# A change to a kernel

A Trainium2 kernel in raw Bass. Each change is traced through the code before it is run; then its result is given, and at the end why.

## The inputs

The reference program's inputs, by name, type and shape:

~~~text
x: float32 [1250, 768]
src: int32 [40000]
dst: int32 [40000]
L0_gnn_W1: float32 [768, 1024]
L0_gnn_a_src1: float32 [4, 256]
L0_gnn_a_dst1: float32 [4, 256]
L0_gnn_b1: float32 [1024]
L0_gnn_g1: float32 [1024]
L0_gnn_be1: float32 [1024]
L0_gnn_Wr1: float32 [768, 1024]
L0_gnn_br1: float32 [1024]
L0_gnn_W2: float32 [1024, 768]
L0_gnn_a_src2: float32 [1, 768]
L0_gnn_a_dst2: float32 [1, 768]
L0_gnn_b2: float32 [768]
L0_gnn_g2: float32 [768]
L0_gnn_be2: float32 [768]
L0_gnn_Wr2: float32 [1024, 768]
L0_gnn_br2: float32 [768]
L0_ffn_W1: float32 [8, 768, 384]
L0_ffn_b1: float32 [8, 384]
L0_ffn_W2: float32 [8, 384, 768]
L0_ffn_b2: float32 [8, 768]
L0_ffn_Wr: float32 [768, 8]
L0_ffn_br: float32 [8]
~~~

## The kernel

This version passes the check below. Parts that the changes do not touch are left out, as marked.

~~~python
from contextlib import ExitStack
import numpy as np
import concourse.bass as bass
from concourse import mybir
F32 = mybir.dt.float32
BF16 = mybir.dt.bfloat16
I32 = mybir.dt.int32
U32 = mybir.dt.uint32
I16 = mybir.dt.int16
U16 = mybir.dt.uint16
ALU = mybir.AluOpType
ACT = mybir.ActivationFunctionType
AX = mybir.AxisListType.X
ds = bass.ds
N, D = 1250, 768
TP, NT = 125, 10
H, HC = 4, 256
C1 = H * HC
NE = 40000
EG, CG, EK = 80, 4, 125
NCH = EG * CG
GC = 15
WD, NW = 50, 25
WIN = (1, 2, 2, 3, 3, 3, 3, 3, 3, 2)
KD, K1 = D // 128, C1 // 128
X2 = 2 * D
E, FI = 8, 384
KF = FI // 128
CAP = 1280
XR = D + 1 + E
NONE = 1 << 20
NEG = -1.0e30
EPS = 1e-5
SLOPE = 0.2
MAGIC = 12582912.0
CHUNKS = [(0, 4), (4, 4), (8, 2)]
XW = HC + 1
D2 = D // 2
DW = D2 + 1
HN = N // 2
HT = NT // 2
PASSES = 2 * H
EBUF = 4
LM = (5 * 512, 2 * 512)
LM2 = (4 * 512, 0)
RB2 = (3, 7)
RR2 = (0, 1, 2, 4, 5)
PAIR = ((0, 1), (2, 4), (5, 6))
ROUTE = (9, 18, 26, 34, 43, 51, 60, 69, 78)
class Chain:
    def __init__(self, eng, sem):
        self.eng, self.sem, self.base, self.n = eng, sem, 0, 0
    def link(self, ins):
        self.n += 1
        ins.then_inc(self.sem, 1)
        self.eng.wait_ge(self.sem, self.base + self.n)
    def enter(self, trip, per):
        self.kept = self.base + self.n
        self.per = per
        self.base, self.n = self.kept + trip * per, 0
    def leave(self, passes):
        assert self.n == self.per, (self.n, self.per)
        self.base, self.n = self.kept + passes * self.per, 0
def gnn_ffn(nc, x, src, dst, W1, a_src1, a_dst1, b1, g1, be1, Wr1, br1, W2, a_src2, a_dst2, b2, g2, be2, Wr2,
            br2, F1, fb1, F2, fb2, Fr, fbr, out):
    res1_d = nc.dram_tensor("res1_d", (NT, TP, C1), F32, kind="Internal").ap()
    xr_d = nc.dram_tensor("xr_d", (NT, TP, D), F32, kind="Internal").ap()
    adm_d = nc.dram_tensor("adm_d", (2, H, NT, TP), F32, kind="Internal").ap()
    xs_d = nc.dram_tensor("xs_d", (E * CAP, XR), F32, kind="Internal").ap()
    out_t = out.rearrange("(t p) d -> t p d", p=TP)
    with ExitStack() as ctx:
        def region(name, words):
            return ctx.enter_context(nc.sbuf_tensor(name, [128, words], F32))
        def sem(name):
            return ctx.enter_context(nc.semaphore(name))
        RX = region("RX", NT * D)
        RW1 = region("RW1", KD * 2 * C1)
        RC = region("RC", NT * N // 2)
        RW2X = region("RW2X", K1 * X2 + NT * H * XW)
        RW2 = RW2X[:, 0:K1 * X2]
        RXL = RW2X[:, K1 * X2:K1 * X2 + NT * H * XW]
        RB = region("RB", 3 * C1 + 16)
        RK = region("RK", 1324)
        def carver(reg):
            at = [0]
            def take(words, rows=128):
                v = reg[0:rows, at[0]:at[0] + words]
                at[0] += words
                assert at[0] <= reg.shape[1], (at[0], reg.shape)
                return v
            return take
        def r3(v, a):
            return v.rearrange("p (a b) -> p a b", a=a)
        k = carver(RK)
        ident = k(128)
        upper = k(TP, TP)
        identb = k(63).bitcast(BF16)[0:TP, 0:TP]
        negib = k(63).bitcast(BF16)[0:TP, 0:TP]
        ones = k(TP)
# ... lines 100 to 118 left out
        base8 = k(8, TP)
# ... lines 120 to 122 left out
        ohs = k(8, TP)
        acum = k(8, TP)
        posn = k(8, TP)
        jnk8 = k(8, TP)
        posf = k(2, TP)
        fbr_bc = k(8, TP)
# ... lines 129 to 131 left out
        lgk = r3(k(2 * 8, TP), 2)
        tok = k(NT, TP).bitcast(I32)
        wr_sb = r3(k(KD * E), KD)
# ... lines 135 to 200 left out
        xfr = [c(XR, TP), RB[0:TP, 3 * D:3 * D + XR]]
# ... lines 202 to 205 left out
        WE = KD * FI + KF * D
        WRING = 4
# ... lines 208 to 224 left out
        xfT = r3(d(KD * TP), KD)
# ... lines 226 to 235 left out
        TR = 4
# ... lines 237 to 243 left out
        PSA = ctx.enter_context(nc.psum_tensor("PSA", [128, 8 * 512], F32))
        ps = [PSA[:, i * 512:(i + 1) * 512] for i in range(8)]
# ... lines 246 to 331 left out
        row2_done = sem("row2_done")
        norm2_done = sem("norm2_done")
        xr_loaded = [sem(f"xr_loaded{i}") for i in range(2)]
        x1_ready = sem("x1_ready")
        x1_stored = [sem(f"x1_stored{i}") for i in range(2)]
        xf_ready = sem("xf_ready")
        xf_turned = sem("xf_turned")
        xf_kept = sem("xf_kept")
        router_done = sem("router_done")
        top_ready = sem("top_ready")
        rank_done = sem("rank_done")
        pos_ready = sem("pos_ready")
        rows_sent = sem("rows_sent")
        count_done = sem("count_done")
        slots_ready = sem("slots_ready")
        w_in = [sem(f"w_in{i}") for i in range(E)]
        w_ready = sem("w_ready")
        ld_fb = sem("ld_fb")
        xs_loaded = sem("xs_loaded")
        xs_turned = sem("xs_turned")
        xs_kept = sem("xs_kept")
        mm1_done = sem("mm1_done")
        h_added = sem("h_added")
        h_ready = sem("h_ready")
        h_turned = sem("h_turned")
# ... lines 357 to 369 left out
        def step_wait(eng, i):
            p, m = divmod(i, NT)
            if m == NT - 1:
                eng.wait_ge(tile_done, HT * (p + 1))
            else:
                eng.wait_ge(row_step, (NT - 1) * p + m + 1)
        def rows(eng, o, i, s):
            eng.dma_start(o[0:112], i[0:112]).then_inc(s, 16)
            eng.dma_start(o[112:TP], i[112:TP]).then_inc(s, 16)
        @block.sync
        def _(sp):
# ... lines 381 to 391 left out
            def zero_rows(rows_d, i):
                sp.dma_start(rows_d.rearrange("(p a) d -> p a d", p=128)[:, 8 * i:8 * i + 8, :],
                             zrow[:, None, :].to_broadcast([128, 8, XR])).then_inc(xs_zeroed, 16)
# ... lines 395 to 405 left out
            for h in range(1, H):
                for half in range(2):
                    sp.dma_start(rrow[h].rearrange("p (e q d) -> p e q d", e=2, q=2)[:, half],
                                 adm_d[:, h].rearrange("q t d -> q (t d)")[None, :, half * HN:(half + 1) * HN]
                                 .to_broadcast([TP, 2, HN])).then_inc(rrow_loaded[h], 16)
            sp.dma_start(wr_sb, Fr.rearrange("(k p) e -> p k e", p=128)).then_inc(ld_wr, 16)
            sp.dma_start(fbr_bc, fbr[None, :].to_broadcast([TP, E])).then_inc(ld_wr, 16)
            sp.dma_start(off2, be2[None, :].to_broadcast([TP, D])).then_inc(ld_off, 16)
            sp.wait_ge(tile_done, HT * 2)
            sp.dma_start(w2s, W2.rearrange("(k p) c -> p k c", p=128)).then_inc(ld_w2, 16)
            sp.wait_ge(xs_zeroed, NT * 16)
            for m, w in enumerate((b1, g1, be1)):
                sp.dma_start(bia[:, m, :], w[None, :].to_broadcast([TP, C1])).then_inc(ld_bias, 16)
            sp.wait_ge(tile_done, HT * 6)
            sp.dma_start(br1_bc, br1[None, :].to_broadcast([TP, C1])).then_inc(ld_br1, 16)
            rows(sp, rsb, res1_d[0], res_loaded)
            sp.wait_ge(h1_ready, 1)
            rows(sp, rsb, res1_d[1], res_loaded)
            sp.wait_ge(tile_done, HT * PASSES)
            sp.dma_start(xin, br2[None, :].to_broadcast([TP, D])).then_inc(ld_off, 16)
            for m, w in enumerate((a_src2, a_dst2)):
# ... lines 427 to 433 left out
            def store_xr(t):
                sp.wait_ge(xr_ready, t + 1)
                rows(sp, xr_d[t], stg[t % 2], xr_stored[t % 2])
            def load_x(t):
                rows(sp, xin, x_t[t], x_loaded)
# ... lines 439 to 455 left out
            def load_expert(e):
                w0 = (e % WRING) * WE
                sp.dma_start(wbuf[:, w0:w0 + KD * FI].rearrange("p (k f) -> p k f", k=KD),
                             F1[e].rearrange("(k p) f -> p k f", p=128)).then_inc(w_in[e], 16)
                sp.dma_start(wbuf[:, w0 + KD * FI:w0 + WE].rearrange("p (k f) -> p k f", k=KF),
                             F2[e].rearrange("(k p) f -> p k f", p=128)).then_inc(w_in[e], 16)
            def load_xr(t):
                rows(sp, xr[t % 2], xr_d[t], xr_loaded[t % 2])
            for i in range(2):
                sp.wait_ge(xr_stored[i], 32 * HT)
                load_xr(i)
            sp.wait_ge(res2_done, NT)
# ... lines 468 to 473 left out
                    sp.wait_ge(row2_done, NT)
                    sp.dma_start(fb1_bc.rearrange("p (e f) -> p e f", e=E),
                                 fb1[None].to_broadcast([128, E, FI])).then_inc(ld_fb, 16)
                sp.wait_ge(x1_ready, t + 1)
                rows(sp, out_t[t], xr[t % 2], x1_stored[t % 2])
                if t + 2 < NT:
                    sp.wait_ge(x1_stored[t % 2], 32 * (t // 2 + 1))
                    sp.wait_ge(xf_ready, t + 1)
                    load_xr(t + 2)
            for e in range(2):
                sp.wait_ge(w_in[e], 32)
                sp.sem_inc(w_ready, 1)
            sp.wait_ge(rows_sent, 32 * NT)
            sp.dma_start(xs, xs_d[0:128, :]).then_inc(xs_loaded, 16)
            load_expert(2)
            load_expert(3)
            sp.wait_ge(slots_ready, 1)
            for e in range(2, E):
                if e >= WRING:
                    used = sp.value_load(slot_i[0:1, 2, e - WRING:e - WRING + 1], min_val=0, max_val=27)
                    sp.wait_ge(mm2_done, used)
                    load_expert(e)
                sp.wait_ge(w_in[e], 32)
                sp.sem_inc(w_ready, 1)
            for i in range(2):
                sp.wait_ge(x1_stored[i], 32 * HT)
        @block.gpsimd
        def _(pool):
# ... lines 502 to 504 left out
            g.memset(mhalf, -0.5)
            g.memset(ones, 1.0)
            g.affine_select(out=ident, in_=ident, compare_op=ALU.not_equal, fill=1.0, base=0, pattern=[[-1, 128]],
                            channel_multiplier=1).then_inc(ident_ready, 1)
# ... lines 509 to 531 left out
            own.link(g.tensor_copy(iota8, iscr[:, 128:136]))
            own.link(g.tensor_scalar(base8, iota8, float(CAP), None, ALU.mult))
            own.link(g.memset(zrow, 0.0))
            own.link(g.iota(zrow[:, D:D + 1].bitcast(I32), pattern=[[1, 1]], base=NONE, channel_multiplier=0))
            own.link(g.iota(tok, pattern=[[TP, NT]], base=0, channel_multiplier=1))
            g.memset(acum, 0.0).then_inc(consts, 1)
            with pool.Fori(1, NT) as t:
                pool.wait_ge(var_ready, t + 1)
# ... lines 540 to 542 left out
            with pool.Fori(0, NT) as t:
                pool.wait_ge(var_ready, t + NT + 1)
                g.tensor_tensor(rstd, veps, mhalf, ALU.pow).then_inc(rstd_ready, 1)
            pool.wait_ge(tile_done, HT * PASSES)
            g.memset(xl2[:, :, 0:1, D2:DW], 1.0).then_inc(ones2_ready, 1)
            for i in range(2):
                pool.wait_ge(xr_stored[i], 32 * HT)
            own.link(g.iota(iscr2, pattern=[[1, 32]], base=0, channel_multiplier=0))
            own.link(g.tensor_copy(iota32, iscr2))
            own.link(g.memset(one8, 1.0))
            pool.wait_ge(xs_zeroed, NT * 16)
            def scatter(t):
                if t:
                    pool.wait_ge(rows_sent, 32 * t)
                pool.wait_ge(pos_ready, t + 1)
                for m in range(2):
                    g.indirect_dma_start(out=xs_d, out_offset=bass.IndirectOffsetOnAxis(ap=pos_all[:, t, m:m + 1], axis=0),
                                         in_=xfr[t % 2], in_offset=None).then_inc(rows_sent, 16)
            for t in range(NT):
                for m in range(2):
                    pool.wait_ge(var_ready, 2 * NT + 2 * t + m + 1)
                    g.tensor_tensor(rstd, veps, mhalf, ALU.pow).then_inc(rstd_ready, 1)
                if t:
                    scatter(t - 1)
            scatter(NT - 1)
            pool.wait_ge(slots_ready, 1)
            for i in range(2):
                pool.wait_ge(x1_stored[i], 32 * HT)
            def hold(i):
                g.tensor_tensor(pausep[:, i:i + 1], one8[:, 0:1], one8[:, 0:1], ALU.mult)
            def ring(n):
                return pool.snap((n % TR) * (1 + E), min_val=0, max_val=(TR - 1) * (1 + E))
            def get_rows():
                g.indirect_dma_start(out=base, out_offset=None, in_=out,
                                     in_offset=bass.IndirectOffsetOnAxis(ap=tok_g, axis=0), bounds_check=last_row,
                                     oob_is_err=False).then_inc(base_loaded, 16)
            def put_rows():
                g.indirect_dma_start(out=out, out_offset=bass.IndirectOffsetOnAxis(ap=tok_s, axis=0), in_=yb,
                                     in_offset=None, bounds_check=last_row, oob_is_err=False).then_inc(y_stored, 16)
            total = pool.value_load(slot_i[0:1, 2, 7:8], min_val=1, max_val=27)
            last_row = pool.to_reg(N - 1)
# ... lines 584 to 611 left out
        def _(dve):
            v = nc.vector
            own = Chain(dve, dve_own)
            def norm_stats(t):
                for m in range(2):
                    own.link(v.bn_stats(bst[:, m, :], xall[:, t, m * (D // 2):(m + 1) * (D // 2)]))
                v.memset(pause, 0.0)
                own.link(v.bn_aggr(mv, bst))
                v.tensor_scalar(veps, mv[:, 1:2], EPS, None, ALU.add).then_inc(var_ready, 1)
            def norm_apply(t):
                dve.wait_ge(rstd_ready, t + 1)
                if t >= 2:
                    dve.wait_ge(xt_turned, t - 1)
                v.tensor_scalar(xn[t % 2], xall[:, t, :], mv[:, 0:1], rstd, ALU.subtract, ALU.mult).then_inc(xn_ready, 1)
# ... lines 626 to 684 left out
            def wa1_part(k0, k1):
                for i in range(k0 * 2 * H, k1 * 2 * H):
                    kk, m, h = i // (2 * H), i // H % 2, i % H
                    if i >= 3:
                        dve.wait_ge(wa1_step, i - 2)
                    v.tensor_tensor_reduce(
                        out=jnk[:, i % 3, :], in0=w1s[:, kk, h * HC:(h + 1) * HC], in1=abc[:, m, h * HC:(h + 1) * HC],
                        scale=1.0, scalar=0.0, op0=ALU.mult, op1=ALU.add,
                        accum_out=wa1[:, kk, m * H + h:m * H + h + 1]).then_inc(wa1_step, 1)
            w = 0
            for t in range(NT):
# ... lines 696 to 702 left out
                if t in (1, 2):
# ... lines 704 to 708 left out
                    if t == 2:
                        dve.wait_ge(wa1_step, 2 * H * KD)
                        dve.sem_inc(wa1_ready, 1)
            dve.wait_ge(small_kept, NT)
# ... lines 713 to 731 left out
            def join(i):
                dve.wait_ge(exp_ready, i + 1)
                e = ering[:, i % EBUF]
                v.tensor_tensor(e[:, 0], e[:, 0], e[:, 1], ALU.max).then_inc(exp_joined, 1)
            def weigh(i):
                p, m = divmod(i, NT)
                dve.wait_ge(exp_joined, i + 1)
                e = ering[:, i % EBUF, 0]
                v.scalar_tensor_tensor(e, e, 2.0, cnt[:, m, (p % 2) * HN:(p % 2 + 1) * HN], ALU.min,
                                       ALU.mult).then_inc(prob_ready, 1)
            def ln_scale(t, h0, h1):
                if h0 == 0:
                    dve.wait_ge(hb_kept, HT * (PASSES - 2) + t + 1)
                    own.link(v.tensor_scalar(rden[:, t, :], hb[:, t, :, HC], 1e-16, None, ALU.add))
                    own.link(v.reciprocal(rden[:, t, :], rden[:, t, :]))
                    if t == 0:
                        dve.wait_ge(ld_bias, 48)
                    if t == 1:
                        dve.wait_ge(tile_done, HT * PASSES)
                    if t >= 2:
                        dve.wait_ge(h1_turned, 2 * (t - 1))
# ... lines 753 to 756 left out
            def ln_stats(t, m):
                own.link(v.bn_stats(bst[:, m, :], hn[t % 2][:, m * 512:(m + 1) * 512]))
                if m == 1:
                    v.memset(pause, 0.0)
                    own.link(v.bn_aggr(mv, bst))
                    v.tensor_scalar(veps, mv[:, 1:2], EPS, None, ALU.add).then_inc(var_ready, 1)
            def ln_gain(t, c0, c1):
                own.link(v.scalar_tensor_tensor(hn[t % 2][:, c0:c1], hn[t % 2][:, c0:c1], mv[:, 0:1], bia[:, 1, c0:c1],
                                                ALU.subtract, ALU.mult))
            def ln_shift(t, c0, c1):
                dve.wait_ge(rstd_ready, NT + t + 1)
                own.link(v.scalar_tensor_tensor(hn[t % 2][:, c0:c1], hn[t % 2][:, c0:c1], rstd, bia[:, 2, c0:c1],
                                                ALU.mult, ALU.add))
            def ln_relu(t, c0, c1):
                dve.wait_ge(res_loaded, 32 * (t + 1))
                own.link(v.scalar_tensor_tensor(hn[t % 2][:, c0:c1], hn[t % 2][:, c0:c1], 0.0, rsb[:, c0:c1], ALU.max, ALU.add))
            def ln_bias(t, c0, c1):
                if t == 0:
                    dve.wait_ge(ld_br1, 16)
                last = v.tensor_tensor(hn[t % 2][:, c0:c1], hn[t % 2][:, c0:c1], br1_bc[:, c0:c1], ALU.add)
                if c1 == C1:
                    last.then_inc(h1_ready, 1)
# ... lines 779 to 792 left out
            def as2(t):
                dve.wait_ge(proj_kept, 2 * t + 2)
                for m, col in enumerate((as2c, ad2c)):
                    last = v.tensor_tensor_reduce(
                        out=jas2[:, t % 2, m],
                        in0=xl2[:, t, :, 0:D2], in1=a2bc[:, m], scale=1.0, scalar=0.0, op0=ALU.mult, op1=ALU.add,
                        accum_out=col[:, t:t + 1])
                last.then_inc(as2_ready, 1)
            def res_out(t):
                dve.wait_ge(x_loaded, 32 * (t + 1))
                own.link(v.tensor_tensor(xin, xin, off2, ALU.add))
                dve.wait_ge(res2_done, t + 1)
                if t >= 2:
                    dve.wait_ge(xr_stored[t % 2], 32 * (t // 2))
                for m in range(2):
                    last = v.tensor_tensor(stg[t % 2][:, m * D2:(m + 1) * D2], ps[RB2[m]][0:TP, 0:D2],
                                           xin[:, m * D2:(m + 1) * D2], ALU.add)
                last.then_inc(xr_ready, 1)
            def ln_tile(t):
                ln_scale(t, 0, H)
                ln_stats(t, 0)
                ln_stats(t, 1)
                ln_gain(t, 0, C1)
                ln_shift(t, 0, C1)
                ln_relu(t, 0, C1)
                ln_bias(t, 0, C1)
# ... lines 819 to 855 left out
            def d_stats(row):
                for m in range(2):
                    own.link(v.bn_stats(bst[:, m, :], row[:, m * D2:(m + 1) * D2]))
                v.memset(pause, 0.0)
                own.link(v.bn_aggr(mv, bst))
                v.tensor_scalar(veps, mv[:, 1:2], EPS, None, ALU.add).then_inc(var_ready, 1)
            def d_norm(t):
                b = t % 2
                c0, c1 = PAIR[t % 3]
                dve.wait_ge(row2_done, t + 1)
                own.link(v.tensor_scalar(rden2[:, b:b + 1], ps[c0][0:TP, D2:DW], 1e-16, None, ALU.add))
                own.link(v.reciprocal(rden2[:, b:b + 1], rden2[:, b:b + 1]))
                for m, c in enumerate((c0, c1)):
                    last = v.scalar_tensor_tensor(hb2[b][:, m * D2:(m + 1) * D2], ps[c][0:TP, 0:D2], rden2[:, b:b + 1],
                                                  bia2[:, 0, m * D2:(m + 1) * D2], ALU.mult, ALU.add)
                last.then_inc(norm2_done, 1)
                dve.wait_ge(norm2_done, t + 1)
                d_stats(hb2[b])
            def d_x1(t):
                b = t % 2
                own.link(v.scalar_tensor_tensor(hb2[b], hb2[b], mv[:, 0:1], bia2[:, 1, :], ALU.subtract, ALU.mult))
                dve.wait_ge(rstd_ready, 2 * NT + 2 * t + 1)
                dve.wait_ge(xr_loaded[b], 32 * (t // 2 + 1))
                v.scalar_tensor_tensor(xr[b], hb2[b], rstd, xr[b], ALU.mult, ALU.add).then_inc(x1_ready, 1)
                dve.wait_ge(x1_ready, t + 1)
                d_stats(xr[b])
            def d_xf(t):
                b = t % 2
                dve.wait_ge(rstd_ready, 2 * NT + 2 * t + 2)
                if t >= 2:
                    dve.wait_ge(rows_sent, 32 * (t - 1))
                    dve.wait_ge(xf_turned, t - 1)
                v.tensor_scalar(xfr[b][:, 0:D], xr[b], mv[:, 0:1], rstd, ALU.subtract, ALU.mult).then_inc(xf_ready, 1)
            def d_top(t):
                b = t % 2
                dve.wait_ge(router_done, t + 1)
                own.link(v.tensor_tensor(lgk[:, b, :], ps[7][0:TP, 256:264], fbr_bc, ALU.add))
                v.memset(pause, 0.0)
                own.link(v.max(mx8, lgk[:, b, :]))
                v.memset(pause, 0.0)
                own.link(v.max_index(ix8, mx8, lgk[:, b, :]))
                own.link(v.tensor_copy(ixf, ix8))
                v.tensor_scalar(oh[:, 0, :], iota8, ixf[:, 0:1], None, ALU.is_equal)
                own.link(v.tensor_scalar(oh[:, 1, :], iota8, ixf[:, 1:2], None, ALU.is_equal))
                v.tensor_tensor(ohs, oh[:, 0, :], oh[:, 1, :], ALU.add).then_inc(top_ready, 1)
                v.tensor_scalar(nmx[:, b:b + 1], mx8[:, 0:1], -1.0, None, ALU.mult).then_inc(gate_arg, 1)
            def d_pos(t):
                b = t % 2
                dve.wait_ge(rank_done, t + 1)
                own.link(v.tensor_tensor(posn, ps[7][0:TP, 272:280], base8, ALU.add))
                own.link(v.tensor_tensor(acum, acum, ohs, ALU.add))
                for m in range(2):
                    own.link(v.tensor_tensor(jnk8, oh[:, m, :], posn, ALU.mult))
                    own.link(v.tensor_reduce(posf[:, m:m + 1], jnk8, AX, ALU.add))
                dve.wait_ge(gate_exp, t + 1)
                own.link(v.reciprocal(gsum[:, b:b + 1], gsum[:, b:b + 1]))
                v.tensor_scalar(xfr[b][:, D + 1:XR], gex[:, b, :], gsum[:, b:b + 1], None, ALU.mult)
                v.tensor_copy(xfr[b][:, D:D + 1].bitcast(I32), tok[:, t:t + 1])
                v.tensor_copy(pos_all[:, t, :], posf).then_inc(pos_ready, 1)
                dve.wait_ge(pos_ready, t + 1)
            dve.wait_ge(ld_d, 32)
            dve.wait_ge(ld_wr, 32)
            for t in range(NT):
                d_norm(t)
                if t:
                    d_top(t - 1)
                d_x1(t)
                if t:
                    d_pos(t - 1)
                d_xf(t)
            d_top(NT - 1)
            d_pos(NT - 1)
            dve.wait_ge(count_done, 1)
            own.link(v.tensor_copy(cnt_f, ps[7][0:1, 0:8]))
            own.link(v.tensor_scalar(n_f, cnt_f, 1.0 / 128, 127.0 / 128 - 0.498, ALU.mult, ALU.add))
            own.link(v.tensor_scalar(n_f, n_f, MAGIC, -MAGIC, ALU.add, ALU.add))
            own.link(v.tensor_scalar(n_f, n_f, 1.0, None, ALU.max))
            own.link(v.tensor_tensor_scan(incl, one8, n_f, 0.0, ALU.mult, ALU.add))
            own.link(v.tensor_scalar(jump, n_f, -128.0, float(CAP), ALU.mult, ALU.add))
            own.link(v.tensor_tensor(past, iota32[:, :, None].to_broadcast([1, 32, E - 1]),
                                     incl[:, None, 0:E - 1].to_broadcast([1, 32, E - 1]), ALU.is_ge))
            own.link(v.tensor_tensor(hops, past, jump[:, None, 0:E - 1].to_broadcast([1, 32, E - 1]), ALU.mult))
            v.tensor_reduce(slot_f[:, 0, :], past, AX, ALU.add)
            own.link(v.tensor_reduce(slot_f[:, 1, :], hops, AX, ALU.add))
# ... lines 940 to 948 left out
            def expert(n):
                return dve.value_load(slot_i[0:1, 0, ds(n, 1)], min_val=0, max_val=E - 1)
            def add_b1(n):
                if isinstance(n, int) and n == 0:
                    e = 0
                else:
                    e = expert(n)
                dve.wait_ge(mm1_done, n + 1)
                if not (isinstance(n, int) and n == 0):
                    dve.wait_ge(h_turned, n)
                v.tensor_tensor(gb, ps[2][:, 0:FI], fb1_bc[:, ds(e * FI, FI)], ALU.add).then_inc(h_added, 1)
            def add_b2(n):
                dve.wait_ge(mm2_done, n + 1)
                dve.wait_ge(bias_ready, n + 1)
                dve.wait_ge(y_ready, n)
                for m in range(2):
                    last = v.scalar_tensor_tensor(ya[:, m * 384:(m + 1) * 384], ps[4 + m][:, 0:384], gate_now,
                                                  fb2g[:, m * 384:(m + 1) * 384], ALU.mult, ALU.add)
                last.then_inc(y_drained, 1)
                dve.wait_ge(y_drained, n + 1)
                dve.wait_ge(base_loaded, n * 16 + 16)
                dve.wait_ge(y_stored, n * 16)
                v.tensor_tensor(yb, ya, base, ALU.add).then_inc(y_ready, 1)
# ... lines 972 to 979 left out
        def _(act):
            s = nc.scalar
            def xt_keep(t):
                act.wait_ge(xt_turned, t + 1)
                s.copy(xTt[t][:, 0:4, :].rearrange("p a b -> p (a b)"), ps[6][:, 0:4 * TP]).then_inc(xt_ready, 1)
                s.copy(xTt[t][:, 4:6, :].rearrange("p a b -> p (a b)"), ps[7][:, 0:2 * TP]).then_inc(xt_ready, 1)
            def dense_keep(t, j):
                act.wait_ge(dense_done, 2 * t + j + 1)
                s.copy(xl[:, t, 2 * j:2 * j + 2, 0:HC], r3(ps[j][0:TP, :], 2)).then_inc(dense_act, 1)
            def hist_keep(w):
                act.wait_ge(hist_done, w + 1)
                s.copy(cnt[:, :, w * WD:(w + 1) * WD], r3(ps[2 + w % 2][0:TP, 0:NT * WD], NT)).then_inc(hist_kept, 1)
            def small_keep(t):
                act.wait_ge(small_done, t + 1)
                s.copy(as_ad[:, t, :], ps[5][0:TP, 400:408]).then_inc(small_kept, 1)
            xt_keep(0)
            w = 0
# ... lines 997 to 1009 left out
            def mask(t):
                if t == 0:
                    act.wait_ge(hist_kept, NW)
                else:
                    act.wait_ge(lm_done, t)
                s.activation(lmt, cnt[:, :, t * TP:(t + 1) * TP], ACT.Relu, bias=ones[0:TP, 0:1],
                             scale=-1.0).then_inc(lmt_ready, 1)
            def res_keep(n):
                t, j = divmod(n, 2)
                act.wait_ge(res1_done, n + 1)
                if t and j == 0:
                    act.wait_ge(res1_stored, 32 * t)
                s.copy(rst[:, j * 512:(j + 1) * 512], ps[j][0:TP, :]).then_inc(res1_kept, 1)
            act.wait_ge(dense_act, 2 * NT)
            mask(0)
            res_keep(0)
            res_keep(1)
            for h in range(H):
                for c, (b0, nb) in enumerate(CHUNKS):
                    i = 3 * h + c
                    act.wait_ge(asb_done, i + 1)
                    s.copy(as_bc[:, h, b0 * TP:(b0 + nb) * TP], ps[2 + i % 3][0:TP, 0:nb * TP]).then_inc(asb_kept, 1)
                if h == 0:
                    mask(1)
# ... lines 1034 to 1039 left out
            def rrow_keep(c):
                act.wait_ge(rrow_done, c + 1)
                s.copy(rrow[0][:, c * 500:(c + 1) * 500], ps[5 + c % 3][0:TP, 0:500]).then_inc(rrow_kept, 1)
            def exps(p, m):
                h, i = p // 2, p * NT + m
# ... lines 1045 to 1055 left out
            def hb_keep(p, i):
                n = HT * p + i
                act.wait_ge(tile_done, n + 1)
                s.copy(hb[:, (p % 2) * HT + i, p // 2, :], ps[n % 7][0:TP, 0:XW]).then_inc(hb_kept, 1)
            def h1_keep(t):
                for m in range(2):
                    act.wait_ge(h1_turned, 2 * t + m + 1)
                    s.copy(h1T[t % 3][:, 4 * m:4 * m + 4, :], r3(ps[5 + m][:, 0:4 * TP], 4)).then_inc(h1_kept, 1)
            def proj_keep(t):
                for m in range(2):
                    act.wait_ge(proj_done, 2 * t + m + 1)
                    s.copy(xl2[:, t, m, 0:D2], ps[m][0:TP, 0:D2]).then_inc(proj_kept, 1)
            for c in range(5):
                rrow_keep(c)
            res_keep(NT + 3)
            act.wait_ge(adm_turned, 1)
            s.copy(admT, ps[7][0:2 * H * NT, 0:TP]).then_inc(admT_ready, 1)
            for i in range(EBUF):
                exps(0, i)
# ... lines 1075 to 1093 left out
            def mask2(t):
                if t >= 2:
                    act.wait_ge(lm2_done, t - 1)
                s.activation(lmt2[:, t % 2], cnt[:, :, t * TP:(t + 1) * TP], ACT.Relu, bias=ones[0:TP, 0:1],
                             scale=-1.0).then_inc(lmt2_ready, 1)
            act.wait_ge(h1_ready, NT)
            mask2(0)
            mask2(1)
            for c, (b0, nb) in enumerate(CHUNKS):
                act.wait_ge(asb2_done, c + 1)
                s.copy(as2_bc[:, b0 * TP:(b0 + nb) * TP], ps[c][0:TP, 0:nb * TP]).then_inc(asb2_kept, 1)
            for t in range(2, NT):
                mask2(t)
            for c in range(5):
                act.wait_ge(rrow2_done, c + 1)
                s.copy(r2row[:, c * 500:(c + 1) * 500], ps[RR2[c]][0:TP, 0:500]).then_inc(rrow2_kept, 1)
            act.wait_ge(rrow2_kept, 5)
            for m in range(NT):
                if m == NT - 1:
                    act.wait_ge(res2_done, NT)
                s.activation(p2[m], r2row[:, 0:N], ACT.Exp, bias=as2c[:, m:m + 1])
                if m:
                    act.wait_ge(exp2_joined, m)
                s.activation(e2b, r2row[:, N:2 * N], ACT.Exp, bias=as2_sl[:, m:m + 1]).then_inc(exp2_ready, 1)
            for t in range(NT):
                act.wait_ge(xf_turned, t + 1)
                s.copy(xfT[:, 0:4, :], r3(ps[3][:, 0:4 * TP], 4)).then_inc(xf_kept, 1)
                s.copy(xfT[:, 4:6, :], r3(ps[7][:, 0:2 * TP], 2)).then_inc(xf_kept, 1)
                act.wait_ge(gate_arg, t + 1)
                s.activation(gex[:, t % 2, :], lgk[:, t % 2, :], ACT.Exp, bias=nmx[:, t % 2:t % 2 + 1],
                             accum_out=gsum[:, t % 2:t % 2 + 1]).then_inc(gate_exp, 1)
            def tg_at(n):
                if isinstance(n, int):
                    return (n % TR) * (1 + E)
                return act.snap((n % TR) * (1 + E), min_val=0, max_val=(TR - 1) * (1 + E))
            def xs_keep(n):
                act.wait_ge(xs_turned, n + 1)
                if not (isinstance(n, int) and n == 0):
                    act.wait_ge(mm1_done, n)
                s.copy(xsT[:, 0:4, :], r3(ps[0][:, 0:512], 4)).then_inc(xs_kept, 1)
                s.copy(xsT[:, 4:6, :], r3(ps[1][:, 0:256], 2)).then_inc(xs_kept, 1)
                at = tg_at(n)
                s.copy(tgr[:, ds(at, 1 + E)].bitcast(I32), xs[:, D:XR].bitcast(I32)).then_inc(tg_kept, 1)
            def load_xs(n):
                row = act.value_load(slot_i[0:1, 1, ds(n, 1)], min_val=0, max_val=E * CAP - 128)
                act.wait_ge(xs_turned, n)
                act.wait_ge(tg_kept, n)
                act.dma_start(xs, xs_d[ds(row, 128), :]).then_inc(xs_loaded, 16)
            def bias2(n):
                e = act.value_load(slot_i[0:1, 0, ds(n, 1)], min_val=0, max_val=E - 1)
                at = act.snap(tg_at(n) + e + 1, min_val=1, max_val=TR * (1 + E) - 1)
                if not (isinstance(n, int) and n == 0):
                    act.wait_ge(y_drained, n)
                act.wait_ge(tg_kept, n + 1)
                s.copy(gate_now, tgr[:, ds(at, 1)]).then_inc(gate_set, 1)
                act.wait_ge(gate_set, n + 1)
                s.activation(fb2g, fb2_bc[:, ds(e * D, D)], ACT.Copy, scale=gate_now).then_inc(bias_ready, 1)
            def gelu(n):
                act.wait_ge(h_added, n + 1)
                s.activation(gb, gb, ACT.Gelu).then_inc(h_ready, 1)
            def h_keep(n):
                act.wait_ge(h_turned, n + 1)
                if not (isinstance(n, int) and n == 0):
                    act.wait_ge(mm2_done, n)
                s.copy(hT, r3(ps[3][:, 0:FI], KF)).then_inc(h_kept, 1)
            xs_keep(0)
            act.wait_ge(slots_ready, 1)
# ... lines 1161 to 1176 left out
        def _(pe):
# ... lines 1178 to 1180 left out
            def turn_x(t):
                pe.wait_ge(xn_ready, t + 1)
                if t:
                    pe.wait_ge(xt_ready, 2 * t)
                for kk in range(KD):
                    last = tr(ps[6 + kk // 4][:, (kk % 4) * TP:(kk % 4 + 1) * TP], xn[t % 2][:, kk * 128:(kk + 1) * 128], idt)
                last.then_inc(xt_turned, 1)
            def dense(t, j):
                if t == 0:
                    pe.wait_ge(ld_w1[j], 16)
                else:
                    pe.wait_ge(dense_act, 2 * t - 1 + j)
                for kk in range(KD):
                    last = mm(ps[j][0:TP, :], xTt[t][:, kk, :], w1s[:, kk, j * 512:(j + 1) * 512], start=(kk == 0),
                              stop=(kk == KD - 1))
                last.then_inc(dense_done, 1)
            def small(t):
                if t == 0:
                    pe.wait_ge(wa1_ready, 1)
                else:
                    pe.wait_ge(small_kept, t)
                for kk in range(KD):
                    last = mm(ps[5][0:TP, 400:408], xTt[t][:, kk, :], wa1[:, kk, :], start=(kk == 0), stop=(kk == KD - 1))
                last.then_inc(small_done, 1)
# ... lines 1205 to 1238 left out
            mm(ps[2][0:1, 0:NW], lhc[:, 0:1], ident[0:NW, 0:NW], start=True, stop=True)
            mm(ps[2][0:1, 32:32 + NW], lhc[:, 2:3], ident[0:NW, 0:NW], start=True, stop=True).then_inc(range_rows, 1)
            w = 0
            for t in range(NT):
# ... lines 1243 to 1258 left out
            def spread(out, col):
                return mm(out, col.to_broadcast([TP, TP]), idt, start=True, stop=True)
            def mask_turn(t, lm0, src):
                for m in range(NT):
                    c0 = lm0 + m * TP
                    cut = min(TP, -c0 % 512)
                    for n0, n1 in ((0, cut), (cut, TP)):
                        if n1 > n0:
                            last = mm(PSA[0:TP, c0 + n0:c0 + n1], src[:, m, :], negib[:, n0:n1], start=True, stop=True)
                return last
            def res1(n):
                t, j = divmod(n, 2)
                if n == 0:
                    pe.wait_ge(ld_wr1, 16)
                    pe.wait_ge(dense_act, 2 * NT)
                if n >= 2:
                    pe.wait_ge(res1_kept, n - 1)
                for kk in range(KD):
                    last = mm(ps[j][0:TP, :], xTt[t][:, kk, :], wr1s[:, kk, j * 512:(j + 1) * 512], start=(kk == 0),
                              stop=(kk == KD - 1))
                last.then_inc(res1_done, 1)
# ... lines 1280 to 1304 left out
            def rrow_turn(h, c):
                bank = 5 + c % 3
                if c >= 3:
                    pe.wait_ge(rrow_kept, c - 2)
                for n in range(4):
                    half, q, i = (4 * c + n) // 10, (4 * c + n) // 5 % 2, (4 * c + n) % 5
                    last = spread(ps[bank][0:TP, n * TP:(n + 1) * TP], adm[:, q, h, half * HT + i:half * HT + i + 1])
                last.then_inc(rrow_done, 1)
            def turn_h1(t):
                pe.wait_ge(h1_ready, t + 1)
                if t:
                    pe.wait_ge(h1_kept, 2 * t)
                else:
                    pe.wait_ge(hb_kept, HT * (PASSES - 1))
                for m in range(2):
                    for q in range(4):
                        last = tr(ps[5 + m][:, q * TP:(q + 1) * TP], hn[t % 2][:, (4 * m + q) * 128:(4 * m + q + 1) * 128], idt)
                    last.then_inc(h1_turned, 1)
# ... lines 1323 to 1326 left out
            pe.wait_ge(rrow_kept, 3)
            tr(ps[7][0:2 * H * NT, 0:TP], adm.rearrange("p q h t -> p (q h t)"), idt).then_inc(adm_turned, 1)
            for n in range(NT + 4, 2 * NT):
                res1(n)
# ... lines 1331 to 1347 left out
            def proj(t):
                pe.wait_ge(h1_kept, 2 * t + 2)
                if t:
                    pe.wait_ge(proj_kept, 2 * t)
                else:
                    pe.wait_ge(hb_kept, HT * (PASSES - 1) + 2)
                for m in range(2):
                    for kk in range(K1):
                        last = mm(ps[m][0:TP, 0:D2], h1T[t % 3][:, kk, :], w2s[:, kk, m * D2:(m + 1) * D2], start=(kk == 0),
                                  stop=(kk == K1 - 1))
                    last.then_inc(proj_done, 1)
            def res2(t, i0, i1):
                if i0 == 0 and t:
                    pe.wait_ge(xr_ready, t)
                for i in range(i0, i1):
                    m, kk = divmod(i, K1)
                    if t == 0 and kk == 0:
                        pe.wait_ge(ld_wr2[m], 16)
                    last = mm(ps[RB2[m]][0:TP, 0:D2], h1T[t % 3][:, kk, :], wr2s[:, kk, m * D2:(m + 1) * D2], start=(kk == 0),
                              stop=(kk == K1 - 1))
                if i1 == 2 * K1:
                    last.then_inc(res2_done, 1)
            turn_h1(0)
            pe.wait_ge(ld_w2, 16)
            for t in range(NT):
# ... lines 1373 to 1375 left out
                if t == 1:
                    pe.wait_ge(hb_kept, HT * PASSES)
                if 1 <= t <= NT - 3:
                    res2(t - 1, 0, 2 * K1)
# ... lines 1380 to 1406 left out
            def d_row(t, m):
                pe.wait_ge(prob2_ready, m + 1)
                if m == 0 and t >= 3:
                    pe.wait_ge(norm2_done, t - 2)
                for c in range(2):
                    last = mm(ps[PAIR[t % 3][c]][0:TP, 0:DW - c], p2[m][:, t * TP:(t + 1) * TP], xl2[:, m, c, 0:DW - c],
                              start=(m == 0), stop=(m == NT - 1))
                if m == NT - 1:
                    last.then_inc(row2_done, 1)
            def d_route(t):
                pe.wait_ge(xf_ready, t + 1)
                if t == 0:
                    pe.wait_ge(xr_ready, NT)
                else:
                    pe.wait_ge(xf_kept, 2 * t)
                    pe.wait_ge(pos_ready, t)
                for kk in range(KD):
                    last = tr(ps[(3, 7)[kk // 4]][:, (kk % 4) * TP:(kk % 4 + 1) * TP], xfr[t % 2][:, kk * 128:(kk + 1) * 128],
                              idt)
                last.then_inc(xf_turned, 1)
            def d_logits(t):
                pe.wait_ge(xf_kept, 2 * t + 2)
                for kk in range(KD):
                    last = mm(ps[7][0:TP, 256:264], xfT[:, kk, :], wr_sb[:, kk, :], start=(kk == 0), stop=(kk == KD - 1))
                last.then_inc(router_done, 1)
            def d_rank(t):
                pe.wait_ge(top_ready, t + 1)
                mm(ps[7][0:TP, 272:280], upper[0:TP, :], ohs, start=True, stop=False)
                mm(ps[7][0:TP, 272:280], ones[0:TP, 0:TP], acum, start=False, stop=True).then_inc(rank_done, 1)
            pe.wait_ge(ones2_ready, 1)
            pe.wait_ge(rrow2_kept, 5)
            for m in range(NT):
                for t in range(2):
                    d_row(t, m)
            pe.wait_ge(ld_wr, 32)
            for t in range(2, NT):
                for m in range(NT):
                    d_row(t, m)
                    step = (t - 2) * NT + m
                    if step in ROUTE:
                        d_route(ROUTE.index(step))
                    if step - 2 in ROUTE:
                        d_logits(ROUTE.index(step - 2))
                    if step - 5 in ROUTE:
                        d_rank(ROUTE.index(step - 5))
            for t in (NT - 2, NT - 1):
                if t == NT - 1:
                    d_route(t)
                d_logits(t)
                d_rank(t)
            pe.wait_ge(pos_ready, NT)
            mm(ps[7][0:1, 0:8], ones[0:TP, 0:1], acum, start=True, stop=True).then_inc(count_done, 1)
            def expert(n):
                return pe.value_load(slot_i[0:1, 0, ds(n, 1)], min_val=0, max_val=E - 1)
            def xs_turn(n):
                pe.wait_ge(xs_loaded, 16 * (n + 1))
                if not (isinstance(n, int) and n == 0):
                    pe.wait_ge(xs_kept, 2 * n)
                for kk in range(KD):
                    last = tr(ps[kk // 4][:, (kk % 4) * 128:(kk % 4 + 1) * 128], xs[:, kk * 128:(kk + 1) * 128], ident)
                last.then_inc(xs_turned, 1)
            def mm1(n):
                e = 0 if isinstance(n, int) and n == 0 else expert(n)
                w0 = 0 if isinstance(n, int) and n == 0 else pe.snap((e % WRING) * WE, min_val=0, max_val=(WRING - 1) * WE)
                pe.wait_ge(w_ready, e + 1)
                pe.wait_ge(xs_kept, 2 * n + 2)
                if not (isinstance(n, int) and n == 0):
                    pe.wait_ge(h_added, n)
                for kk in range(KD):
                    last = mm(ps[2][:, 0:FI], xsT[:, kk, :], wbuf[:, ds(w0 + kk * FI, FI)], start=(kk == 0),
                              stop=(kk == KD - 1))
                last.then_inc(mm1_done, 1)
            def mm2(n):
                e = expert(n)
                w0 = pe.snap((e % WRING) * WE + KD * FI, min_val=0, max_val=WRING * WE)
                pe.wait_ge(h_kept, n + 1)
                if not (isinstance(n, int) and n == 0):
                    pe.wait_ge(y_drained, n)
                for kk in range(KF):
                    for c in range(2):
                        last = mm(ps[4 + c][:, 0:384], hT[:, kk, :], wbuf[:, ds(w0 + kk * D + c * 384, 384)],
                                  start=(kk == 0), stop=(kk == KF - 1))
                last.then_inc(mm2_done, 1)
            def h_turn(n):
                pe.wait_ge(h_ready, n + 1)
                if not (isinstance(n, int) and n == 0):
                    pe.wait_ge(h_kept, n)
                for kk in range(KF):
                    last = tr(ps[3][:, kk * 128:(kk + 1) * 128], gb[:, kk * 128:(kk + 1) * 128], ident)
                last.then_inc(h_turned, 1)
# ... lines 1497 to 1508 left out
_INS = ["x", "src", "dst", "L0_gnn_W1", "L0_gnn_a_src1", "L0_gnn_a_dst1", "L0_gnn_b1", "L0_gnn_g1", "L0_gnn_be1",
# ... lines 1510 to 1512 left out
def kernel(**inputs):
# ... lines 1514 to 1517 left out
    for name in _INS:
        a = np.ascontiguousarray(inputs[name])
        arrays[f"in_{name}"] = a
        args.append(nc.dram_tensor(f"in_{name}", a.shape, mybir.dt.from_np(a.dtype), kind="ExternalInput").ap())
    args.append(nc.dram_tensor("out_0", (N, D), F32, kind="ExternalOutput").ap())
# ... lines 1523 to 1526 left out
~~~

## The check

Each version is built for the chip and then run in the instruction-level simulator with its race detector on. The run must end, and the outputs must be finite and agree with the reference within bounds. A version can fail by a data race, a semaphore race, a deadlock, NaN or inf, wrong values, a read of memory that it has not written, or a refusal by the build. The simulator fills memory that was never written with NaN and refuses most reads of bytes that still belong to an earlier tile.

## Change 1, to the kernel above

~~~diff
--- before.py
+++ after.py
@@ -46,6 +46,7 @@
 RB2 = (3, 7)
 RR2 = (0, 1, 2, 4, 5)
 PAIR = ((0, 1), (2, 4), (5, 6))
+RT = (NT - 1) * (7,) + (0,)
 ROUTE = (9, 18, 26, 34, 43, 51, 60, 69, 78)
 class Chain:
     def __init__(self, eng, sem):
@@ -341,7 +342,7 @@
         top_ready = sem("top_ready")
         rank_done = sem("rank_done")
         pos_ready = sem("pos_ready")
-        rows_sent = sem("rows_sent")
+        rows_sent = [sem(f"rows_sent{i}") for i in range(2)]
         count_done = sem("count_done")
         slots_ready = sem("slots_ready")
         w_in = [sem(f"w_in{i}") for i in range(E)]
@@ -483,7 +484,8 @@
             for e in range(2):
                 sp.wait_ge(w_in[e], 32)
                 sp.sem_inc(w_ready, 1)
-            sp.wait_ge(rows_sent, 32 * NT)
+            for i in range(2):
+                sp.wait_ge(rows_sent[i], 32 * HT)
             sp.dma_start(xs, xs_d[0:128, :]).then_inc(xs_loaded, 16)
             load_expert(2)
             load_expert(3)
@@ -552,12 +554,11 @@
             own.link(g.memset(one8, 1.0))
             pool.wait_ge(xs_zeroed, NT * 16)
             def scatter(t):
-                if t:
-                    pool.wait_ge(rows_sent, 32 * t)
+                pool.wait_ge(rows_sent[t % 2], 32 * (t // 2))
                 pool.wait_ge(pos_ready, t + 1)
                 for m in range(2):
                     g.indirect_dma_start(out=xs_d, out_offset=bass.IndirectOffsetOnAxis(ap=pos_all[:, t, m:m + 1], axis=0),
-                                         in_=xfr[t % 2], in_offset=None).then_inc(rows_sent, 16)
+                                         in_=xfr[t % 2], in_offset=None).then_inc(rows_sent[t % 2], 16)
             for t in range(NT):
                 for m in range(2):
                     pool.wait_ge(var_ready, 2 * NT + 2 * t + m + 1)
@@ -883,13 +884,13 @@
                 b = t % 2
                 dve.wait_ge(rstd_ready, 2 * NT + 2 * t + 2)
                 if t >= 2:
-                    dve.wait_ge(rows_sent, 32 * (t - 1))
+                    dve.wait_ge(rows_sent[b], 32 * (t // 2))
                     dve.wait_ge(xf_turned, t - 1)
                 v.tensor_scalar(xfr[b][:, 0:D], xr[b], mv[:, 0:1], rstd, ALU.subtract, ALU.mult).then_inc(xf_ready, 1)
             def d_top(t):
                 b = t % 2
                 dve.wait_ge(router_done, t + 1)
-                own.link(v.tensor_tensor(lgk[:, b, :], ps[7][0:TP, 256:264], fbr_bc, ALU.add))
+                own.link(v.tensor_tensor(lgk[:, b, :], ps[RT[t]][0:TP, 256:264], fbr_bc, ALU.add))
                 v.memset(pause, 0.0)
                 own.link(v.max(mx8, lgk[:, b, :]))
                 v.memset(pause, 0.0)
@@ -902,7 +903,7 @@
             def d_pos(t):
                 b = t % 2
                 dve.wait_ge(rank_done, t + 1)
-                own.link(v.tensor_tensor(posn, ps[7][0:TP, 272:280], base8, ALU.add))
+                own.link(v.tensor_tensor(posn, ps[RT[t]][0:TP, 272:280], base8, ALU.add))
                 own.link(v.tensor_tensor(acum, acum, ohs, ALU.add))
                 for m in range(2):
                     own.link(v.tensor_tensor(jnk8, oh[:, m, :], posn, ALU.mult))
@@ -917,14 +918,15 @@
             dve.wait_ge(ld_wr, 32)
             for t in range(NT):
                 d_norm(t)
-                if t:
+                if 1 <= t < NT - 1:
                     d_top(t - 1)
                 d_x1(t)
-                if t:
+                if 1 <= t < NT - 1:
                     d_pos(t - 1)
                 d_xf(t)
-            d_top(NT - 1)
-            d_pos(NT - 1)
+            for t in (NT - 2, NT - 1):
+                d_top(t)
+                d_pos(t)
             dve.wait_ge(count_done, 1)
             own.link(v.tensor_copy(cnt_f, ps[7][0:1, 0:8]))
             own.link(v.tensor_scalar(n_f, cnt_f, 1.0 / 128, 127.0 / 128 - 0.498, ALU.mult, ALU.add))
@@ -1115,10 +1117,17 @@
                 if m:
                     act.wait_ge(exp2_joined, m)
                 s.activation(e2b, r2row[:, N:2 * N], ACT.Exp, bias=as2_sl[:, m:m + 1]).then_inc(exp2_ready, 1)
+            def xf_keep(t):
+                act.wait_ge(xf_turned, t + 1)
+                if t == NT - 1:
+                    act.wait_ge(router_done, t)
+                s.copy(xfT[:, 0:4, :], r3(ps[3][:, 0:4 * TP], 4)).then_inc(xf_kept, 1)
+                s.copy(xfT[:, 4:6, :], r3(ps[RT[t]][:, 0:2 * TP], 2)).then_inc(xf_kept, 1)
             for t in range(NT):
-                act.wait_ge(xf_turned, t + 1)
-                s.copy(xfT[:, 0:4, :], r3(ps[3][:, 0:4 * TP], 4)).then_inc(xf_kept, 1)
-                s.copy(xfT[:, 4:6, :], r3(ps[7][:, 0:2 * TP], 2)).then_inc(xf_kept, 1)
+                if t < NT - 1:
+                    xf_keep(t)
+                if t == NT - 2:
+                    xf_keep(NT - 1)
                 act.wait_ge(gate_arg, t + 1)
                 s.activation(gex[:, t % 2, :], lgk[:, t % 2, :], ACT.Exp, bias=nmx[:, t % 2:t % 2 + 1],
                              accum_out=gsum[:, t % 2:t % 2 + 1]).then_inc(gate_exp, 1)
@@ -1419,20 +1428,21 @@
                     pe.wait_ge(xr_ready, NT)
                 else:
                     pe.wait_ge(xf_kept, 2 * t)
-                    pe.wait_ge(pos_ready, t)
+                    if t < NT - 1:
+                        pe.wait_ge(pos_ready, t)
                 for kk in range(KD):
-                    last = tr(ps[(3, 7)[kk // 4]][:, (kk % 4) * TP:(kk % 4 + 1) * TP], xfr[t % 2][:, kk * 128:(kk + 1) * 128],
+                    last = tr(ps[(3, RT[t])[kk // 4]][:, (kk % 4) * TP:(kk % 4 + 1) * TP], xfr[t % 2][:, kk * 128:(kk + 1) * 128],
                               idt)
                 last.then_inc(xf_turned, 1)
             def d_logits(t):
                 pe.wait_ge(xf_kept, 2 * t + 2)
                 for kk in range(KD):
-                    last = mm(ps[7][0:TP, 256:264], xfT[:, kk, :], wr_sb[:, kk, :], start=(kk == 0), stop=(kk == KD - 1))
+                    last = mm(ps[RT[t]][0:TP, 256:264], xfT[:, kk, :], wr_sb[:, kk, :], start=(kk == 0), stop=(kk == KD - 1))
                 last.then_inc(router_done, 1)
             def d_rank(t):
                 pe.wait_ge(top_ready, t + 1)
-                mm(ps[7][0:TP, 272:280], upper[0:TP, :], ohs, start=True, stop=False)
-                mm(ps[7][0:TP, 272:280], ones[0:TP, 0:TP], acum, start=False, stop=True).then_inc(rank_done, 1)
+                mm(ps[RT[t]][0:TP, 272:280], upper[0:TP, :], ohs, start=True, stop=False)
+                mm(ps[RT[t]][0:TP, 272:280], ones[0:TP, 0:TP], acum, start=False, stop=True).then_inc(rank_done, 1)
             pe.wait_ge(ones2_ready, 1)
             pe.wait_ge(rrow2_kept, 5)
             for m in range(NT):
@@ -1449,11 +1459,11 @@
                         d_logits(ROUTE.index(step - 2))
                     if step - 5 in ROUTE:
                         d_rank(ROUTE.index(step - 5))
-            for t in (NT - 2, NT - 1):
-                if t == NT - 1:
-                    d_route(t)
-                d_logits(t)
-                d_rank(t)
+            d_logits(NT - 2)
+            d_route(NT - 1)
+            d_rank(NT - 2)
+            d_logits(NT - 1)
+            d_rank(NT - 1)
             pe.wait_ge(pos_ready, NT)
             mm(ps[7][0:1, 0:8], ones[0:TP, 0:1], acum, start=True, stop=True).then_inc(count_done, 1)
             def expert(n):
~~~

### Trace

1. Hunks in diff order.
 - `RT`: nine 7s, then a 0, so `RT[9]` is 0.
 - `rows_sent` becomes two semaphores, one per tile parity.
 - SP waits for 32*HT = 160 on each.
 - `scatter(t)` waits and increments on `rows_sent[t % 2]`.
 - `d_xf` waits `rows_sent[b] >= 32 * (t // 2)`.
 - `d_top` and `d_pos` read bank `RT[t]`.
 - The DVE loop drops `d_top(8)`/`d_pos(8)` from trip 9 and runs them after it.
 - ACT gains `xf_keep`; `xf_keep(9)` runs before tile 8's gate exp and waits `router_done` 9.
 - `d_route(9)` drops its `pos_ready` wait; `d_route`, `d_logits` and `d_rank` use `RT[t]`.
 - The PE tail becomes logits 8, route 9, rank 8, logits 9, rank 9.

2. Parity counts. Before tile t, the tiles of its parity number t//2: none for t=0 and 1, one (tile 0) for t=2, two (1, 3) for t=5, four (1, 3, 5, 7) for t=9. Each adds 2*16 = 32. So `32 * (t // 2)` equals everything issued on that semaphore before `scatter(t)`. Can a later increment meet the `d_xf(t)` wait? `scatter(t)` waits `pos_ready` t+1, which `d_pos(t)` posts after `d_xf(t)` on DVE, so the value is exact. Totals are 5*32 = 160 each, matching SP. Waits for 0 at t=0 and 1 hold at once; `dve.wait_ge(y_stored, n * 16)` has the same form with n=0.

3. Are the source rows safe? `d_xf(9)` overwrites `xfr[1][:, 0:D]`: its last readers are `scatter(7)` (`rows_sent[1]` >= 128) and `d_route(7)` (`xf_turned` >= 8). `d_pos(8)` later writes the tail columns of `xfr[0]`; `d_xf(8)` had already waited `rows_sent[0]` >= 128, tile 6 included. `d_pos(9)` follows `d_xf(9)` likewise. Both buffers are covered.

4. Scatters of tiles t-1 and t may now be in flight together into `xs_d`. The Trainium skill's DMA page orders no two DMAs without a completion wait, so do rows repeat? A position is `base8` plus the rank from `upper`@`ohs` and `ones`@`acum`, and `acum` grows by `ohs` each tile, so rows differ across tiles and between a token's two experts. The m=0 and m=1 DMAs were already unordered on the same tensor. SP reads `xs_d` only after both totals. Distinct rows leave nothing to order.

5. Bank 0 for tile 9. `PAIR[9 % 3]` is (0, 1), so `d_row(9, m)` accumulates there and `d_norm(9)` reads it. Could `d_route(9)` overwrite it early? It waits `xf_ready` 10, posted by `d_xf(9)`; before that DVE executed `dve.wait_ge(norm2_done, 10)`, after both reads of banks 0 and 1. No later `d_row` exists. Bank 3, the other target, was last read by `xf_keep(8)`, and `xf_kept` >= 18 covers that. Columns 0:250 of bank 0 are written on all 128 partitions by kk=4 and 5 and read as `ps[RT[t]][:, 0:2 * TP]`: same bank, same width.

6. Removed `pos_ready` 9 wait at `d_route(9)`: what did it guard? Bank 7 against `d_top(8)`/`d_pos(8)`, and indirectly `xfT`. Route 9 no longer touches bank 7. In bank 7, `d_logits(8)` follows `xf_kept` 18 (ACT's read over) and `d_route(8)`'s `pos_ready` 8 (`d_pos(7)`'s read over). `d_rank(8)` waits `top_ready` 9, after `d_top(8)` read 256:264. The count matmul waits `pos_ready` 10, so `d_pos(8)`'s read is over too. No two engines meet in that bank.

7. `xfT`: `xf_keep(9)` overwrites what `d_logits(8)` reads. `act.wait_ge(router_done, t)` with t=9 needs nine logits groups, so logits 8 has completed. `d_logits(9)` waits `xf_kept` 20, both copies, then writes bank 0 columns 256:264 after ACT has read it.

8. Rest of bank 0: `d_top(9)` reads after `router_done` 10; `d_rank(9)` waits `top_ready` 10; `d_pos(9)` reads after `rank_done` 10. The accumulate groups come one after another, each with `start=True` first, so the PSUM page's hazard of two open groups in one bank does not arise. `xs_turn(0)` next writes bank 0, behind `xs_loaded`, behind `rows_sent[1]` = 160, behind `pos_ready` 10.

9. Deadlock check on the tail. DVE runs norm 9, x1 9, xf 9, top 8, pos 8, top 9, pos 9.
 - `d_norm(9)` needs `row2_done` 10, PE step 79, before the tail.
 - `d_xf(9)` needs `rows_sent[1]` 128: `scatter(7)`, issued in Pool trip 8 after `pos_ready` 8, which `d_pos(7)` posts in DVE trip 8.
 - Its `rstd_ready` 40 comes from Pool trip 9 ahead of `scatter(8)`, which waits `pos_ready` 9.
 - PE: logits 8 needs `xf_kept` 18; route 9 needs `xf_ready` 10, posted before DVE reaches `d_top(8)`.
 - ACT: `xf_keep(9)` needs `xf_turned` 10 and `router_done` 9, both now posted; then exp 8 needs `gate_arg` 9 from `d_top(8)`.
 - `d_pos(8)` needs `rank_done` 9 and `gate_exp` 9: rank 8 needs only `top_ready` 9. Tile 9 follows in sequence.
 Every arrow points backwards.

10. Small tiles. `d_top(9)` rewrites single-buffered `oh` and `ohs`: `d_pos(8)` precedes it on DVE and waited `rank_done` 9. `acum` grows in `d_pos(8)` after that same wait, and `d_rank(9)` reads it after `top_ready` 10. `lgk[1]` was last read by exp 7, whose `gate_exp` 8 `d_pos(7)` awaited. `mv` and `rstd` are consumed by `d_xf(9)` before the moved blocks, which do not write them.

11. Semaphore races: `router_done` goes to 10 only after PE waits `xf_kept` 20 (past ACT's wait for 9) and `top_ready` 9 (past DVE's). `xf_turned` and `xf_kept` still have one incrementing engine each. The left-out lines show no other use of `rows_sent`, and none is guessed.

12. No fault was found. The riskiest new access is `d_route(9)` writing bank 0, which held tile 9's aggregation; `pe.wait_ge(xf_ready, t + 1)` closes it, with `norm2_done` awaited before `d_xf(9)`. The next riskiest is the overlapped scatter, closed by distinct rows. The forecast is a pass.

Verdict before the run: it passes the check (chance of passing: 90 in 100).

### Result

The version passed the check. It also gave the right result on a Trainium2 chip.

## Why change 1 passed

A near version failed with a semaphore race:

~~~text
SemaphoreRace: Pool (I-485) increments semaphore 208:rows_sent from 32 to 48 and is not ordered after DVE (I-5606)'s wait for it >= 32, which can be met by Pool (I-474) (incremented it to 16), Pool (I-477) (incremented it to 32) and also by Pool (I-477) (incremented it to 32) and this update: on hardware the wait may pass after either.
~~~

From that version to this one (the hunks that bear on the fault; 9 others are left out):

~~~diff
--- before.py
+++ after.py
@@ -342,5 +343,5 @@
         rank_done = sem("rank_done")
         pos_ready = sem("pos_ready")
-        rows_sent = sem("rows_sent")
+        rows_sent = [sem(f"rows_sent{i}") for i in range(2)]
         count_done = sem("count_done")
         slots_ready = sem("slots_ready")
@@ -553,8 +555,9 @@
             pool.wait_ge(xs_zeroed, NT * 16)
             def scatter(t):
+                pool.wait_ge(rows_sent[t % 2], 32 * (t // 2))
                 pool.wait_ge(pos_ready, t + 1)
                 for m in range(2):
                     g.indirect_dma_start(out=xs_d, out_offset=bass.IndirectOffsetOnAxis(ap=pos_all[:, t, m:m + 1], axis=0),
-                                         in_=xfr[t % 2], in_offset=None).then_inc(rows_sent, 16)
+                                         in_=xfr[t % 2], in_offset=None).then_inc(rows_sent[t % 2], 16)
             for t in range(NT):
                 for m in range(2):
@@ -882,5 +885,5 @@
                 dve.wait_ge(rstd_ready, 2 * NT + 2 * t + 2)
                 if t >= 2:
-                    dve.wait_ge(rows_sent, 32 * (t - 1))
+                    dve.wait_ge(rows_sent[b], 32 * (t // 2))
                     dve.wait_ge(xf_turned, t - 1)
                 v.tensor_scalar(xfr[b][:, 0:D], xr[b], mv[:, 0:1], rstd, ALU.subtract, ALU.mult).then_inc(xf_ready, 1)
~~~

The easiest break was letting two tiles' scatters be in flight together. In the near version `scatter` had no wait on `rows_sent`, and both parities incremented that one semaphore. DVE's wait for 32 is `dve.wait_ge(rows_sent, 32 * (t - 1))` at t=2. The message says the rise from 32 to 48 (I-485, likely tile 1's first DMA) is not ordered after it, so that update could help meet a wait meant for I-474 and I-477 (likely tile 0's pair). `xfr[0]` could then be overwritten while tile 0's scatter still read it; not run on a chip.

Here `rows_sent[t % 2]` takes tile 1's increments off that counter, and `dve.wait_ge(rows_sent[b], 32 * (t // 2))` asks for exactly the earlier tiles of its parity: 32 at t=2, 128 at t=9. The next increment on that semaphore comes from `scatter(t)`, behind `pool.wait_ge(pos_ready, t + 1)`, which DVE posts after `d_xf(t)`. The kernel before the change was protected by `pool.wait_ge(rows_sent, 32 * t)`.

The deciding rule is in the message and on the Trainium skill's DMA page: a wait must not be able to pass on the increments of a DMA that it is not meant for; here, where DVE's waits ask for only a part of the total, each `xfr` buffer in flight has its own semaphore. A tile's own two DMAs may share one, because every wait asks for the sum of both.

The moved tail holds as well: tile 9 routes through bank 0 only after `xf_ready` 10, behind `norm2_done` 10.

The trace in hindsight. The forecast was right. Step 2 decided it: it asked whether a later increment can meet the `d_xf(t)` wait and closed that with `pos_ready`, the very fault of the near version. The counts recompute: 160 per semaphore, 128 at t=9, `row2_done` 10 at step 79, `rstd_ready` 40. Step 11 rests partly on left-out lines for "no other use of `rows_sent`". The result settles the doubts over bank 0, `xfT` and the tail's wait cycle in the simulator, and the chip run gave the right result. Step 4's distinct scatter rows were argued from the code; the pass agrees with it.

To carry over. When a change lets DMAs of two buffers be in flight together, check that each buffer has its own completion semaphore or that every wait on a shared one asks for the sum of both, that each wait equals the sum of the increments it is meant for, and that the next increment is ordered behind that wait or behind the increments that the wait counts.
